# A change to a kernel

A Trainium2 kernel in Tile. Each change is traced through the code before it is run; then its result is given, and at the end why.

## The inputs

From the reference program:

~~~python
kernel_name = 'mk_conv_preact_d2_conv_nhwc64_2f6f09'
~~~

The reference program's inputs, by name, type and shape:

~~~text
x: float32 [1, 512, 512, 64]
L0_conv_sequence_mask: int32 [1, 512]
L0_conv_norm_w: float32 [64]
L0_conv_norm_b: float32 [64]
L0_conv_left_w: float32 [64, 64]
L0_conv_left_b: float32 [64]
L0_conv_right_w: float32 [64, 64]
L0_conv_right_b: float32 [64]
L0_conv_lgate_w: float32 [64, 64]
L0_conv_lgate_b: float32 [64]
L0_conv_rgate_w: float32 [64, 64]
L0_conv_rgate_b: float32 [64]
L0_conv_ogate_w: float32 [64, 64]
L0_conv_ogate_b: float32 [64]
L0_conv_onorm_w: float32 [64]
L0_conv_onorm_b: float32 [64]
L0_conv_out_w: float32 [64, 64]
L0_conv_out_b: float32 [64]
L1_conv_w_real: float32 [64, 64, 12, 12]
L1_conv_w_imag: float32 [64, 64, 12, 12]
~~~

## The kernel

This version passes the check below. Parts that the changes do not touch are left out, as marked.

~~~python
from contextlib import ExitStack
import numpy as np
import concourse.bass as bass
import concourse.tile as tile
from concourse import mybir
from concourse._compat import with_exitstack
F32 = mybir.dt.float32
I32 = mybir.dt.int32
AF = mybir.ActivationFunctionType
ALU = mybir.AluOpType
AX = mybir.AxisListType
PSUM = bass.MemoryType.PSUM
DRAM = bass.MemoryType.DRAM
P = 128
N = 512
C = 64
S = 4
HALF = N // 2
RB = 8
NB = N // RB
U = RB // 2
G = 32
MODES = 12
M2 = 2 * MODES
EPS = 1e-5
JC = 32
NJ = N // JC
K = 2 * P
# ... lines 29 to 32 left out
def conv_preact_kernel(ctx: ExitStack, tc: tile.TileContext, t: dict):
    nc = tc.nc
    x, out = t["x"], t["out"]
    const = ctx.enter_context(tc.tile_pool(name="const", bufs=1))
    dram = ctx.enter_context(tc.tile_pool(name="dram", bufs=1, space=DRAM))
# ... lines 38 to 41 left out
    mask_i32 = const.tile([P, 4], I32, name="mask_i32")
    nc.sync.dma_start(mask_i32, t["sequence_mask"].rearrange("o (b p) -> p (o b)", p=P))
    def load_const(name, shape):
        c = const.tile(shape, F32, name=name)
        nc.scalar.dma_start(c, t[name])
        return c
    rank_p = const.tile([P, 4], F32, name="rank_p")
    slot_t = const.tile([P, 4, 2 + M2], F32, name="slot_t")
    slot_row = const.tile([1, N], I32, name="slot_row")
    src_i = const.tile([P, 4, NJ], I32, name="src_i")
    few_i = const.tile([P, NJ // 2], F32, name="few_i")
    n_i = const.tile([1, 1], I32, name="n_i")
    with tc.tile_pool(name="ix", bufs=1) as xp, tc.tile_pool(
        name="ixp", bufs=1, space=PSUM
    ) as xps, tc.manual_schedule():
        def load_here(queue, name, shape):
            c = xp.tile(shape, F32, name=name)
            queue.dma_start(c, t[name])
            return c
        table = load_here(nc.scalar, "c_table", [P, 4, 2 + M2])
# ... lines 62 to 65 left out
        center = load_const("c_center", [P, P])
# ... lines 67 to 70 left out
        nc.sync.dma_start(few_i, t["c_iota"][:, : NJ // 2])
# ... lines 72 to 75 left out
        nc.tensor.matmul(cum_ps[:, 0:4], tri, valid, start=True, stop=True)
        nc.tensor.matmul(cum_ps[:, 4:8], ones, valid, start=True, stop=True)
        cum = xp.tile([P, 8], F32, name="cum")
        nc.vector.tensor_copy(cum, cum_ps)
        for b in range(1, 4):
            nc.vector.tensor_add(cum[:, 4 + b : 5 + b], cum[:, 4 + b : 5 + b], cum[:, 3 + b : 4 + b])
        nc.vector.tensor_add(cum[:, 1:4], cum[:, 1:4], cum[:, 4:7])
        nc.vector.tensor_copy(n_i, cum[0:1, 7:8])
        rest = xp.tile([P, 4], F32, name="rest")
        nc.vector.scalar_tensor_tensor(rest, table[:, :, 0], cum[:, 7:8], cum[:, 0:4], ALU.add, ALU.subtract)
        d = xp.tile([P, 4], F32, name="rank_d")
        nc.vector.scalar_tensor_tensor(d, cum[:, 0:4], -1.0, rest, ALU.add, ALU.subtract)
        nc.vector.tensor_mul(d, d, valid)
        nc.vector.tensor_add(rank_p, d, rest)
        hot = xp.tile([P, 4, N], F32, name="hot")
        def mark(sb):
            for b in range(4):
                one = slice(sb * P, (sb + 1) * P)
                nc.vector.tensor_scalar(hot[:, b, one], iota[:, one], rank_p[:, b : b + 1], None, ALU.is_equal)
        mark(0)
        for sb in range(4):
# ... lines 97 to 105 left out
            nc.vector.tensor_scalar(base, slot_t[:, sb, 0:1], float(NJ), None, ALU.mult)
            nc.vector.tensor_scalar(src_i[:, sb, :], iota[:, :NJ], base, None, ALU.add)
# ... lines 108 to 112 left out
        nc.vector.tensor_scalar(slot_row, row_ps, float(K), None, ALU.min)
    weights, biases = {}, {}
    def load_weights(pool, queue):
# ... lines 116 to 121 left out
        loaded = []
# ... lines 123 to 127 left out
        ):
            raw = pool.tile([P, P], F32, name="raw_" + name)
# ... lines 130 to 138 left out
        def make(keep, slots=None):
            with tc.tile_pool(name="wps", bufs=2, space=PSUM) as wps:
                for name, nw, nb, raw, b, k in loaded:
# ... lines 142 to 147 left out
                    weights[name] = home.tile([P, P], F32, name="w_" + name)
# ... lines 149 to 193 left out
    def group_norm_affine(keep, sets, each, name, with_mean=lambda: None, with_variance=lambda ab: None):
# ... lines 195 to 197 left out
        with tc.tile_pool(name="gn_" + name, bufs=1) as gp, tc.tile_pool(
            name="gnp_" + name, bufs=1, space=PSUM
        ) as gps:
# ... lines 201 to 224 left out
            rs = rsqrt(gp, var_ps, 1.0 / n, EPS, [P, groups])
# ... lines 226 to 232 left out
    def spectral(ab2, mode):
        with tc.tile_pool(name="sw", bufs=1) as sw, tc.tile_pool(name="sps", bufs=1, space=PSUM) as sps, tc.tile_pool(
            name="spq", bufs=2, space=PSUM
        ) as spq:
# ... lines 237 to 273 left out
            of = sw.tile([P, MODES, P], F32, name="of")
# ... lines 275 to 283 left out
            for hb in range(4):
                hs = slice(hb * P, (hb + 1) * P)
# ... lines 286 to 296 left out
    def general(gc):
        lr_d = dram.tile([2, 2, C, N, HALF], F32, name="lr_d")
        gate_d = dram.tile([2, C, N, HALF], F32, name="gate_d")
        tri_d = dram.tile([2, C, N, HALF], F32, name="tri_d")
# ... lines 301 to 304 left out
        with tc.tile_pool(name="wprep", bufs=1) as wp:
# ... lines 306 to 311 left out
        with tc.tile_pool(name="mprep", bufs=1) as mp:
# ... lines 313 to 317 left out
            mk = mp.tile([P, 4], I32, name="mk")
# ... lines 319 to 331 left out
        with tc.tile_pool(name="st1", bufs=1) as sp:
            stats = sp.tile([P, G, NCH, 6], F32, name="stats1")
            with tc.tile_pool(name="st1x", bufs=3) as xp:
# ... lines 335 to 350 left out
        def layer_norm_sums(ps_pool, sq_pool, var, u, src):
            cps = ps_pool.tile([P, N], F32, name="center_ps", tag="a")
            nc.tensor.matmul(cps, center, src, start=True, stop=True)
            sq = sq_pool.tile([P, N], F32, name="sq")
# ... lines 355 to 357 left out
        def layer_norm_rstd(pool, var):
# ... lines 359 to 362 left out
            rs = pool.tile([P, U * 4 * 2], F32, name="ln_rs")
# ... lines 364 to 374 left out
        with tc.tile_pool(name="bx", bufs=3) as xp, tc.tile_pool(name="bg", bufs=3) as gp, tc.tile_pool(
            name="bw", bufs=3
        ) as wk, tc.tile_pool(name="bo", bufs=2) as op, tc.tile_pool(name="bpa", bufs=3, space=PSUM) as pa, tc.tile_pool(
            name="bpv", bufs=1, space=PSUM
        ) as pv, tc.tile_pool(name="bpp", bufs=4, space=PSUM) as pp:
# ... lines 380 to 412 left out
                    nc.tensor.matmul(ops, weights["ogate"], xn, start=True, stop=True)
# ... lines 414 to 425 left out
        with tc.tile_pool(name="cin", bufs=3) as ip, tc.tile_pool(name="cout", bufs=3) as op, tc.tile_pool(
            name="cps", bufs=6, space=PSUM
        ) as pp:
# ... lines 429 to 453 left out
        with tc.tile_pool(name="st2", bufs=1) as sp:
            stats = sp.tile([P, G, NB, 6], F32, name="stats2")
            with tc.tile_pool(name="dx", bufs=3) as xp, tc.tile_pool(name="dt", bufs=3) as tp, tc.tile_pool(
# ... lines 457 to 506 left out
        with tc.tile_pool(name="ex", bufs=4) as xp, tc.tile_pool(name="ei", bufs=4) as ip, tc.tile_pool(
            name="eps", bufs=6, space=PSUM
        ) as pp:
            for q in range(NB):
                xt = xp.tile([P, RB, S, C], F32, name="ex_t")
                flat = xt.rearrange("p h s c -> p h (s c)")
# ... lines 513 to 520 left out
    def compact(fc):
        left_d = dram.tile([C, K, K], F32, name="left_d")
        right_d = dram.tile([C, K, K], F32, name="right_d")
        u_d = dram.tile([P, K + 1, 2, C], F32, name="u_d")
        modes_d = dram.tile([N, M2, C], F32, name="modes_d")
        tri_d = dram.tile([C, K, K], F32, name="tri_d")
        tiles = x.rearrange("o h (k j) c -> (o h k) (j c)", k=NJ)
# ... lines 528 to 534 left out
        def gather(dst, src, idx, r, jc):
            nc.gpsimd.indirect_dma_start(
                out=dst, out_offset=None, in_=src, in_offset=bass.IndirectOffsetOnAxis(ap=idx[:, r, jc : jc + 1], axis=0)
            )
        def slots_of(engine, jc, first=0, last=JC):
            regs = []
            for k in range(first, last, 16):
                _, some = nc.values_load_multi_w_load_instructions(
                    slot_row[0:1, jc * JC + k : jc * JC + min(k + 16, last)], engines=(engine,), min_val=0, max_val=K,
                    skip_runtime_bounds_check_because="a rank is not negative, and the minimum with K was taken",
                )
                regs += some
            return regs
        with tc.tile_pool(name="xc", bufs=1) as cp:
            xc = cp.tile([P, K + 1, 2, C], F32, name="xc")
            with tc.tile_pool(name="f1", bufs=1) as sp, tc.tile_pool(name="f1x", bufs=2) as xp, tc.tile_pool(
                name="f1y", bufs=4
            ) as yp, tc.tile_pool(name="f1p", bufs=6, space=PSUM) as pt, tc.manual_schedule():
# ... lines 553 to 566 left out
                for jc in range(NJ):
                    if jc % quarter == 0:
                        stats = sp.tile([P, 1, 16 * quarter, 6], F32, name="stats1c")
                    for r in range(4):
                        flat = xgs[jc][1][r].rearrange("p j c -> p (j c)")
# ... lines 572 to 590 left out
            with tc.tile_pool(name="fn", bufs=2) as np_, tc.tile_pool(name="fw", bufs=2) as wk, tc.tile_pool(
                name="fr", bufs=3
            ) as rp, tc.tile_pool(name="fg", bufs=1) as sp, tc.tile_pool(name="fo", bufs=5) as op, tc.tile_pool(
                name="fpt", bufs=2, space=PSUM
            ) as pt, tc.tile_pool(name="fpc", bufs=1, space=PSUM) as pc, tc.tile_pool(
                name="fpp", bufs=1, space=PSUM
            ) as pp, tc.manual_schedule():
                groups = K // 4
                totals, rss, rbs, xns, todo = {}, {}, {}, {}, []
# ... lines 600 to 608 left out
                def centered(q):
                    cps = pc.tile([P, 8, C], F32, name="cc_ps")
                    for i in range(4):
                        nc.tensor.matmul(
                            cps[:, 2 * i : 2 * i + 2, :], gts(q)[:, i * P : (i + 1) * P], center, start=True, stop=True
                        )
                    sq = wk.tile([P, 8, C], F32, name="sqc")
                    nc.scalar.activation(sq, cps, AF.Square)
                    k, n = divmod(q, QB)
                    if n == 0:
                        totals[k] = rp.tile([P, QB * 8], F32, name="total")
                    return sq, totals[k][:, 8 * n : 8 * n + 8]
                def factors(k):
# ... lines 622 to 647 left out
                for q in range(-lead - 1, groups):
# ... lines 649 to 662 left out
                    if live(lead):
                        sq, total = centered(q + lead)
# ... lines 665 to 679 left out
                    if live(0):
                        for side, dst in enumerate((left_d, right_d)):
                            nc.sync.dma_start(
                                dst[:, 4 * q : 4 * q + 4, :].rearrange("c j k -> c (j k)"),
                                res[side * C : (side + 1) * C].rearrange("c j r k -> c (j r k)"),
                            )
        rows_of = {}
        with tc.tile_pool(name="rb", bufs=2) as rp, tc.tile_pool(name="rbp", bufs=2, space=PSUM) as rps:
            for name in ("ogate", "out"):
                wide = rp.tile([P, P], F32, name="wide_" + name, tag="wide")
                nc.vector.tensor_copy(wide, biases[name].to_broadcast([P, P]))
                ps = rps.tile([P, C], F32, name="row_" + name, tag="row")
                nc.tensor.matmul(ps, wide, ident[:, :C], start=True, stop=True)
                rows_of[name] = fc.tile([P, C], F32, name="bias_row_" + name)
                nc.vector.tensor_copy(rows_of[name], ps)
        nc.gpsimd.dma_start(u_d[:, K, 0, :], rows_of["out"])
        nc.gpsimd.dma_start(u_d[:, K, 1, :], rows_of["out"])
        center_x = fc.tile([P, P], F32, name="center_x")
        gate_x = fc.tile([P, P], F32, name="gate_x")
        nc.vector.tensor_scalar(center_x, center, ab1[:, 0:1], None, ALU.mult)
        nc.vector.tensor_scalar(gate_x, weights["ogate"], ab1[:, 0:1], None, ALU.mult)
        with tc.tile_pool(name="tri", bufs=1) as trp:
            places = trp.tile([P, K * 2 * C], F32, name="places")
            dst_i = fc.tile([P, 4, NJ // 2], I32, name="dst_i")
            base = fc.tile([P, 4], F32, name="dst_base")
            nc.vector.tensor_scalar(base, rank_p, float(NJ // 2), None, ALU.mult)
            for b in range(4):
                nc.vector.tensor_scalar(dst_i[:, b, :], few_i, base[:, b : b + 1], None, ALU.add)
            mask_s = fc.tile([P, K], F32, name="mask_s")
            mask_own = fc.tile([P, 2], F32, name="mask_own")
            with tc.tile_pool(name="mk", bufs=1) as mk, tc.tile_pool(name="mkp", bufs=1, space=PSUM) as mps:
                mask_ps = mps.tile([P, K], F32, name="mask_ps")
                for b in range(2):
                    wide = mk.tile([P, P], F32, name=f"wide{b}")
                    nc.vector.tensor_copy(wide, slot_t[:, b, 1:2].to_broadcast([P, P]))
                    nc.tensor.matmul(mask_ps[:, b * P : (b + 1) * P], wide, ident, start=True, stop=True)
                nc.vector.tensor_copy(mask_s, mask_ps)
                own = mk.tile([P, 2, P], F32, name="own")
                nc.vector.tensor_mul(
# ... lines 719 to 724 stand in the diff
                name="tpo", bufs=3, space=PSUM
            ) as ps_o, tc.manual_schedule():
                raws, turned_c, sides_c = {}, {}, {}
                def load_sides(c):
                    for name, src in (("left", left_d), ("right", right_d)):
                        raws[name, c] = ip.tile([P, 2, K], F32, name=name + "_raw")
                        nc.sync.dma_start(raws[name, c], src[c].rearrange("(p b) k -> p b k", b=2))
                def turn_sides(c):
                    for name in ("left", "right"):
                        raw = raws.pop((name, c))
                        tps = turned_c[name, c] = ps_t.tile([P, 2, K], F32, name="side_ps")
                        for kb in range(2):
                            for b in range(2):
                                nc.tensor.transpose(
                                    tps[:, kb, b * P : (b + 1) * P], raw[:, b, kb * P : (kb + 1) * P], ident
                                )
                def keep_sides(c):
                    lt = tp.tile([P, 2, K], F32, name="left_t")
                    nc.vector.tensor_copy(lt, turned_c.pop(("left", c)))
                    rt = tp.tile([P, 2, K], F32, name="right_t")
                    tps = turned_c.pop(("right", c))
# ... lines 746 to 751 left out
                def product(c):
                    lt, rt = sides_c.pop(c)
                    ps = ps_o.tile([P, 2, K], F32, name="tri_c_ps")
# ... lines 755 to 757 left out
                                ps[:, b, :], lt[:, kb, b * P : (b + 1) * P], rt[:, kb, :], start=(kb == 0), stop=(kb == 1)
                            )
                    out_t = op.tile([P, 2, K], F32, name="tri_t")
                    for b in range(2):
                        nc.vector.scalar_tensor_tensor(
# ... lines 763 to 768 stand in the diff
                    if c + 2 < C:
                        turn_sides(c + 2)
                    if 0 <= c + 1 < C:
                        keep_sides(c + 1)
                    if c >= 0:
# ... lines 774 to 785 stand in the diff
                nc.scalar.dma_start(col_basis, t["c_table"][:, :, 2:])
                turn = lp.tile([P, P], F32, name="turn")
                nc.scalar.dma_start(turn, t["c_turn"])
                last_basis = lp.tile([P, 8, M2], F32, name="last_basis")
                nc.scalar.dma_start(last_basis, t["c_last_basis"])
                last_mask = lp.tile([P, M2], F32, name="last_mask")
# ... lines 792 to 800 stand in the diff
                def columns(h, pool):
                    q = P if h < 3 else P - JC
                    by = modes_t.rearrange("p (m k) c -> p m (k c)", k=2)
                    ps = pool.tile([P, 4, P], F32, name="t_ps").rearrange("p i k -> p (i k)")[:, : MODES * M2]
                    ps = ps.rearrange("p (m n) -> p m n", m=MODES)
# ... lines 806 to 810 left out
                def fetch(h):
                    q = P if h < 3 else P - JC
                    (nc.scalar if h == 3 else nc.sync).dma_start(modes_t[:q], modes_d[h * P : h * P + q])
                spread_e = places[:, 7 * 64 * C - 8 * 2 * MODES * M2 : 7 * 64 * C]
                spread_e = spread_e.rearrange("p (j k m n) -> p j k m n", j=8, k=2, m=MODES)
                def prepare(some):
                    for i in some:
                        nc.scalar.mul(spread_e[:, :, i // MODES, i % MODES, :], last_basis, last_mask[:, i : i + 1])
                free = 3 * 64 * C + C * MODES * MODES
                buffers = [place(7)[:, JC:], places[:, free : free + JC * C].rearrange("p (n c) -> p n c", c=C)]
                buffers += [place(2)[:, r * JC : (r + 1) * JC] for r in range(2)]
                ranked = [h.rearrange("s (k j) c -> (s k) (j c)", k=NJ // 2) for h in x1_h]
                tiles_left = [(jc, b) for jc in range(NJ) for b in range(4)]
                fetched = {}
                def fetch_rows(i):
                    jc, b = tiles_left[i]
                    fetched[jc, b] = buffers[i % AHEAD]
                    gather(fetched[jc, b].rearrange("p j c -> p (j c)"), ranked[jc // 8], dst_i, b, jc % 8)
# ... lines 829 to 871 stand in the diff
                            nc.tensor.transpose(tps[:, i, :], flat[:, o : o + P], ident)
                        xts[s] = tp.tile([P, 4, P], F32, name="xt_c")
                        nc.scalar.activation(xts[s], tps, AF.Identity, bias=ab1[:, 2:3])
                    def times(pool, name, s, w):
                        ps = pool.tile([P, 8, C], F32, name=name)
# ... lines 877 to 908 stand in the diff
                            totals[k % 2][:, 8 * (n - 1) : 8 * (n + 1)], sqs.pop(s // 2), AX.X, ALU.add
                        )
                    def root(k):
                        rss[k] = small.tile([P, SIZE * 8], F32, name="rs_n")
                        nc.scalar.activation(rss[k], totals[k % 2], AF.Sqrt, bias=eps, scale=1.0 / C)
                    def load(k, r):
                        jc, half = units[k]
# ... lines 916 to 925 stand in the diff
                            u = us[jc][:, 16 * (c % 2) : 16 * (c % 2) + 16, c // 2, :]
                        else:
                            u = rows_of["out"].unsqueeze(1).to_broadcast([P, 16, C])
                        nc.gpsimd.tensor_mul(zs[k, c], zs[k, c], u)
                    def added(k, c):
                        xr = x_of(k)[:, 16 * c : 16 * c + 16, :]
                        nc.gpsimd.tensor_add(xr, xr, zs.pop((k, c)))
                    def finished():
                        z = zs.pop((last, 3))
                        made = [ps_c.tile([P, 8, C], F32, name="c_ps") for _ in range(2)]
                        for i, ps in enumerate(made):
                            u = bias_ps["out"].unsqueeze(1).to_broadcast([P, 8, C])
                            nc.vector.tensor_mul(ps, z[:, 8 * i : 8 * i + 8, :], u)
                        for i, ps in enumerate(made):
                            xr = x_of(last)[:, 48 + 8 * i : 56 + 8 * i, :]
                            nc.vector.tensor_add(xr, xr, ps)
                    def store(k, r):
                        jc, half = units[k]
                        b = 2 * half + r
                        nc.sync.dma_start(
                            x1_h[jc // 8][b * P : (b + 1) * P, (jc % 8) * JC : (jc % 8 + 1) * JC, :].rearrange("p j c -> p (j c)"),
                            x_of(k)[:, r * JC : (r + 1) * JC].rearrange("p j c -> p (j c)"),
                        )
                    def transform(k, r):
                        jc, half = units[k]
                        if k % 2 == 0 and r == 0:
                            fs[jc] = ps_f.tile([P, N], F32, name="f_ps")
                        for g in range(4):
                            o = r * JC + 8 * g
                            nc.tensor.matmul(
                                fs[jc][32 * g : 32 * g + 32, :], hb[:, 2 * half + r, :],
                                x_of(k)[:, o : o + 8, :].rearrange("p j c -> p (j c)"),
                                start=(k % 2 == 0 and r == 0), stop=(k % 2 == 1 and r == 1), tile_position=(0, 32 * g),
                            )
                    def save(jc):
                        ft = places[:, 7 * 64 * C + M2 * C : 7 * 64 * C + 32 * C].rearrange("p (j c) -> p j c", c=C)
                        nc.scalar.copy(ft.rearrange("p j c -> p (j c)"), fs.pop(jc))
                        if jc == NJ - 1:
                            ps = ends[0].rearrange("p m n -> p (m n)")
                            for j in range(8):
                                for k in range(2):
                                    e = spread_e[:, j, k].rearrange("p m n -> p (m n)")
                                    nc.tensor.matmul(
                                        ps[k * C : (k + 1) * C], ft[:, j, :], e,
                                        start=False, stop=(j == 7), tile_position=(0, k * C),
                                    )
                            return
                        for g in range(4):
                            o = jc * JC + 8 * g
                            queue = nc.scalar if jc == NJ - 2 else nc.sync
                            queue.dma_start(modes_d[o : o + 8].rearrange("j m c -> m j c"), ft[32 * g : 32 * g + M2])
                    def statistics(k, groups):
                        if k % 4 == 0 and 0 in groups:
                            st[k // 4] = s1.tile([P, G, 4, 6], F32, name="stats2c", bufs=2)
                        for g in groups:
                            nc.vector.bn_stats(st[k // 4][:, g, k % 4, :], x_of(k)[:, :, 2 * g : 2 * g + 2])
                    def join_means(i):
                        means, m2, n, _ = chunks(sets, st[i])
                        nc.vector.tensor_reduce(sum_ps[0], means, AX.X, ALU.add)
                        nc.vector.tensor_reduce(sum_ps[1], m2, AX.X, ALU.add)
                        less_mean(means, sum_ps[0], n)
                    def join_squares(i):
                        means = chunks(sets, st[i])[0]
                        nc.scalar.activation(means, means, AF.Square)
                        nc.scalar.copy(sets[0][:, :, i], sum_ps[0])
                    def join_rest(i):
                        means, _, _, count = chunks(sets, st[i])
                        between = s1.tile([P, G], F32, name="between")
                        nc.vector.tensor_reduce(between, means, AX.X, ALU.add)
# ... lines 995 to 1111 stand in the diff
                                nc.sync.dma_start(
                                    wide[part * C : (part + 1) * C, o], t[name][:, o].rearrange("c o m n -> c o (m n)")
                                )
                with tc.tile_pool(name="lq", bufs=1) as qp, tc.tile_pool(name="lx0", bufs=1) as xp0, tc.tile_pool(
                    name="lx1", bufs=1
                ) as xp1, tc.tile_pool(name="lx2", bufs=1) as xp2:
                    xps = (xp0, xp1, xp2)
                    picks = qp.tile([P, MODES, 3 * 36], F32, name="picks")
                    for i, xp in enumerate(xps):
                        buffers += [xp.tile([P, JC, C], F32, name=f"lx_t{i}_{j}") for j in range((2, 2, 1)[i])]
                        if i > 0:
                            buffers += [place(i - 1)[:, r * JC : (r + 1) * JC] for r in range(2)]
                    spare = places[:, 7 * 64 * C - 8 * 2 * MODES * M2 : 7 * 64 * C]
                    buffers += [spare[:, i * JC * C : (i + 1) * JC * C].rearrange("p (n c) -> p n c", c=C) for i in range(2)]
# ... lines 1126 to 1135 left out
                    with tc.tile_pool(name="sps", bufs=1, space=PSUM) as sps:
# ... lines 1137 to 1144 left out
                        def join_modes(ab):
                            nc.vector.tensor_add(v[:, 0], sums[:, :, :MODES], turned[:, :, MODES:])
                            nc.vector.tensor_sub(v[:, 1], turned[:, :, :MODES], sums[:, :, MODES:])
                            for k in range(2):
                                h = slice(k * C, (k + 1) * C)
                                one = v[h, k, 0, 0:1]
# ... lines 1151 to 1178 left out
                    def back_columns(jb, pq, pt, first):
                        it = parts[:, jb // 2, : 256 * 16].rearrange("p (j o) -> p j o", o=16)
                        for g2 in range(2):
# ... lines 1182 to 1190 left out
                            for i in range(2):
                                g = 2 * g2 + i
                                src = pair[i].rearrange("p m k o -> p (m k) o")
                                for k, q in enumerate(qs):
                                    dst = q[:, :, 6 * g : 6 * g + 6].rearrange("p o r -> p r o")
# ... lines 1196 to 1200 left out
                        for o4 in range(4):
# ... lines 1202 to 1205 left out
                            dst = it[:, (jb % 2) * P : (jb % 2 + 1) * P, 4 * o4 : 4 * o4 + 4].rearrange("p j o -> p o j")
# ... lines 1207 to 1210 left out
                    with tc.tile_pool(name="lpq0", bufs=4, space=PSUM) as pq, tc.tile_pool(
# ... lines 1212 to 1214 left out
                    with tc.tile_pool(name="lpq", bufs=2, space=PSUM) as pq, tc.tile_pool(
                        name="lpt", bufs=2, space=PSUM
                    ) as pt, tc.tile_pool(name="lps", bufs=4, space=PSUM) as pp:
# ... lines 1218 to 1243 left out
    with tc.If(rows_with_mask < K + 1) as few:
        with tc.tile_pool(name="fconst", bufs=1) as fc:
            compact(fc)
    with few.Else():
        with tc.tile_pool(name="gconst", bufs=1) as gc:
            general(gc)
def _constants():
    half = np.arange(P) // C
# ... lines 1252 to 1311 left out
~~~

## The check

Each version is built for the chip and then run in the instruction-level simulator with its race detector on. The run must end, and the outputs must be finite and agree with the reference within bounds. A version can fail by a data race, a semaphore race, a deadlock, NaN or inf, wrong values, a read of memory that it has not written, or a refusal by the build. The simulator fills memory that was never written with NaN and refuses most reads of bytes that still belong to an earlier tile. Tile gives a tile its slot at its first write; tiles of one tag take their slots in the order in which the code first writes them, while other ready work may be reordered; a deadlock over slots is found when the kernel is built.

## Change 1, to the kernel above

~~~diff
--- before.py
+++ after.py
@@ -719,6 +719,25 @@
                     own, mask_s.rearrange("p (q b) -> p b q", b=2), ident.unsqueeze(1).to_broadcast([P, 2, P])
                 )
                 nc.vector.tensor_reduce(mask_own, own, AX.X, ALU.add)
+            SIZE = 8
+            LEAD = 13
+            EARLY = 15
+            RING = 5
+            PARTS = K * 2 // 64
+            units = [(jc, half) for jc in range(NJ) for half in ((1, 0) if jc < NJ - 1 else (0, 1))]
+            line = [0, "p0", "p1", "p2"]
+            for k in range(1, len(units)):
+                line.append(k)
+                if k % 2 == 1 and k > 1 and 2 + k // 2 < PARTS:
+                    line.append(f"p{2 + k // 2}")
+            parts_at = {int(one[1:]): i for i, one in enumerate(line) if isinstance(one, str)}
+            at = {one: i for i, one in enumerate(line) if not isinstance(one, str)}
+            part_of = {i: q for q, i in parts_at.items()}
+            unit_of = {i: k for k, i in at.items()}
+            total_g = len(line) * SIZE
+            order = (0, 1, 3, 4, 2)
+            def place(i):
+                return places[:, i * 64 * C : (i + 1) * 64 * C].rearrange("p (n c) -> p n c", c=C)
             with tc.tile_pool(name="ti", bufs=5) as ip, tc.tile_pool(name="tt", bufs=3) as tp, tc.tile_pool(
                 name="to", bufs=4
             ) as op, tc.tile_pool(name="tpt", bufs=5, space=PSUM) as ps_t, tc.tile_pool(
@@ -763,6 +782,11 @@
                             out_t[:, b], ps[:, b, :], mask_own[:, b : b + 1], mask_s, ALU.mult, ALU.mult
                         )
                     nc.sync.dma_start(tri_d[c].rearrange("(p b) i -> p b i", b=2), out_t)
+                def load_first(r):
+                    jc, half = units[0]
+                    dst = place(order[0])[:, r * JC : (r + 1) * JC].rearrange("p j c -> p (j c)")
+                    nc.vector.memset(dst[:, :1], 0.0)
+                    gather(dst, tiles, src_i, 2 * half + r, jc)
                 for c in range(4):
                     load_sides(c)
                 for c in range(-2, C):
@@ -774,12 +798,8 @@
                         product(c)
                     if 4 <= c + 6 < C:
                         load_sides(c + 6)
-            SIZE = 8
-            LEAD = 13
-            RING = 5
-            first = K * 2 // 64
-            units = [(jc, half) for jc in range(NJ) for half in ((1, 0) if jc < NJ - 1 else (0, 1))]
-            total_g = (first + len(units)) * SIZE
+                    if c in (C // 2, 3 * C // 4):
+                        load_first(c // (3 * C // 4))
             with tc.manual_schedule(), tc.tile_pool(name="late", bufs=1) as lp:
                 sets = chunk_sets(lp, 8)
                 col_basis = lp.tile([P, 4, M2], F32, name="col_basis")
@@ -792,9 +812,6 @@
                 nc.scalar.dma_start(last_mask, t["c_last_mask"])
                 sums = lp.tile([P, MODES, M2], F32, name="sums")
                 nc.vector.memset(sums, 0.0)
-                order = (0, 1, 3, 4, 2)
-                def place(i):
-                    return places[:, i * 64 * C : (i + 1) * 64 * C].rearrange("p (n c) -> p n c", c=C)
                 wide = places[:, 3 * 64 * C : 3 * 64 * C + C * MODES * MODES].rearrange("p (a b) -> p a b", a=C)
                 parts = wide.rearrange("p a b -> p (a b)").rearrange("p (k f) -> p k f", k=2)
                 modes_t = places[:, 7 * 64 * C : 7 * 64 * C + M2 * C].rearrange("p (m c) -> p m c", c=C)
@@ -829,43 +846,38 @@
                 ends = []
                 transposed = ExitStack()
                 ps_t = transposed.enter_context(tc.tile_pool(name="np_t", bufs=2, space=PSUM))
-                with tc.tile_pool(name="np_x", bufs=LEAD + 2) as tp, tc.tile_pool(name="np_q", bufs=2) as sqp, tc.tile_pool(
+                with tc.tile_pool(name="np_x", bufs=EARLY + 2) as tp, tc.tile_pool(name="np_q", bufs=2) as sqp, tc.tile_pool(
                     name="np_s", bufs=3
                 ) as small, tc.tile_pool(name="oz", bufs=4) as zp, tc.tile_pool(
                     name="o1", bufs=1
-                ) as s1, tc.tile_pool(name="np_n", bufs=1, space=PSUM) as ps_n, tc.tile_pool(name="opf", bufs=1, space=PSUM) as ps_f, ExitStack() as products:
-                    ps_y = products.enter_context(tc.tile_pool(name="np_b", bufs=2, space=PSUM))
-                    ps_c = ps_w = None
-                    both = lp.tile([P, P], F32, name="both")
-                    for h in range(2):
-                        hs = slice(h * C, (h + 1) * C)
-                        nc.vector.tensor_copy(both[hs, :C], center[hs, hs])
-                        nc.vector.tensor_copy(both[hs, C:], weights["out"][hs, hs])
+                ) as s1, tc.tile_pool(name="np_n", bufs=1, space=PSUM) as ps_n, tc.tile_pool(
+                    name="opf", bufs=1, space=PSUM
+                ) as ps_f, tc.tile_pool(name="np_c", bufs=2, space=PSUM) as ps_c, tc.tile_pool(
+                    name="np_w", bufs=2, space=PSUM
+                ) as ps_w:
                     scratch = ps_n.tile([P, 4, P], F32, name="scratch")
                     sum_ps = [scratch[:, 3, i * G : (i + 1) * G] for i in range(2)]
                     bias_ps = {"out": scratch[:, 2, :C], "ogate": scratch[:, 2, C:]}
                     for name, ps in bias_ps.items():
                         nc.vector.tensor_copy(ps, rows_of[name])
                     totals = [scratch[:, i, : SIZE * 8] for i in range(2)]
-                    factors = [scratch[:, i, SIZE * 8 :] for i in range(2)]
                     eps = lp.tile([P, 1], F32, name="eps")
                     nc.vector.memset(eps, EPS)
                     xts, rss, sqs, us, zs, fs, st = {}, {}, {}, {}, {}, {}, {}
                     last = len(units) - 1
-                    products_t = [place(6).rearrange("p n c -> p (n c)")[:, i * 2 * N : (i + 1) * 2 * N] for i in range(4)]
                     def x_of(k):
                         return place(order[k % RING])
-                    def load_product(q):
+                    def load_product(s):
+                        xts[s] = tp.tile([P, 4, P], F32, name="xt_c")
+                        o = (part_of[s // SIZE] * SIZE + s % SIZE) // 2 * 4 * N + s % 2 * N
                         for h in range(2):
                             nc.sync.dma_start(
-                                products_t[q % 4][h * C : (h + 1) * C],
-                                tri_d.rearrange("c j i -> c (j i)")[:, (2 * q + h) * 2 * N : (2 * q + h + 1) * 2 * N],
+                                xts[s][h * C : (h + 1) * C].rearrange("p i k -> p (i k)"),
+                                tri_d.rearrange("c j i -> c (j i)")[:, o + 2 * h * N : o + (2 * h + 1) * N],
                             )
                     def transpose(s):
                         k, n = divmod(s, SIZE)
-                        if k < first:
-                            return
-                        flat = x_of(k - first).rearrange("p n c -> p (n c)")
+                        flat = x_of(unit_of[k]).rearrange("p n c -> p (n c)")
                         tps = ps_t.tile([P, 4, P], F32, name="t_ps")
                         for i in range(4):
                             o = (8 * n + 2 * i) * C
@@ -877,32 +889,14 @@
                         for i in range(4):
                             nc.tensor.matmul(ps[:, 2 * i : 2 * i + 2, :], xts[s][:, i, :], w, start=True, stop=True)
                         return ps
-                    def centered(s):
-                        if s >= first * SIZE:
-                            return times(ps_c, "c_ps", s, center_x)
-                        ps = ps_y.tile([P, 2, 4, P], F32, name="y_ps")
-                        q, e = divmod(s, 2)
-                        of = products_t[q % 4][:, e * N : (e + 1) * N].rearrange("p (i k) -> p i k", i=4)
-                        for i in range(4):
-                            for h in range(2):
-                                hs = slice(h * C, (h + 1) * C)
-                                nc.tensor.matmul(ps[:, h, i, :], of[hs, i, :], both[hs], start=True, stop=True)
-                        xts[s] = tp.tile([P, 4, P], F32, name="xt_c")
-                        return ps
-                    def raw(s):
-                        return xts[s].rearrange("p h (i c) -> p (h i) c", c=C).rearrange("p (h i) c -> p h i c", h=2)
-                    def of_pair(t, e):
-                        return t.rearrange("p (h e i) c -> p h e i c", h=2, e=2)[:, :, e]
+                    def in_pair(t, e):
+                        return t.rearrange("p (h e i) c -> p e i h c", h=2, e=2)[:, e]
                     def squared(s, cps):
                         n = s % SIZE
                         if n % 2 == 0:
                             sqs[s // 2] = sqp.tile([P, 16, C], F32, name="sq_c")
                         sq = sqs[s // 2][:, 8 * (n % 2) : 8 * (n % 2) + 8, :]
-                        if s >= first * SIZE:
-                            nc.scalar.activation(sq, cps, AF.Square)
-                        else:
-                            nc.scalar.activation(of_pair(sqs[s // 2], n % 2), cps[:, :, :, :C], AF.Square)
-                            nc.scalar.copy(raw(s), cps[:, :, :, C:])
+                        nc.scalar.activation(sq, cps, AF.Square)
                     def summed(s):
                         k, n = divmod(s, SIZE)
                         nc.vector.tensor_reduce(
@@ -916,10 +910,16 @@
                         gather(
                             x_of(k)[:, r * JC : (r + 1) * JC].rearrange("p j c -> p (j c)"), tiles, src_i, 2 * half + r, jc
                         )
-                    def load_u(jc):
+                    waiting = []
+                    def plan_u(jc):
+                        def some(k, regs=[]):
+                            if k % 16 == 0:
+                                regs[:] = slots_of(mybir.EngineType.SP, jc, k, k + 16)
+                            for j in range(k, k + 2):
+                                slot = regs[j % 16]
+                                nc.sync.dma_start(us[jc][:, j], u_d[:, bass.ds(slot, 1)].rearrange("p o r c -> p (o r) c"))
                         us[jc] = place(5 + jc % 2).rearrange("p (j r) c -> p j r c", r=2)
-                        for j, slot in enumerate(slots_of(mybir.EngineType.SP, jc)):
-                            nc.sync.dma_start(us[jc][:, j], u_d[:, bass.ds(slot, 1)].rearrange("p o r c -> p (o r) c"))
+                        waiting.extend(lambda k=k: some(k) for k in range(0, JC, 2))
                     def gated(k, c):
                         jc, half = units[k]
                         if half == 0:
@@ -995,117 +995,117 @@
                         nc.vector.scalar_tensor_tensor(
                             sets[1][:, :, i], sum_ps[1], 1.0 / count, between, ALU.mult, ALU.add
                         )
-                    loaded = 0
+                    loads = {}
+                    for u in range(1, len(units)):
+                        at_k = max(at[u] - 3, at[u - 5] + 2 if u >= 5 else 0)
+                        loads[at_k * SIZE + 3], loads[at_k * SIZE + 6] = (u, 0), (u, 1)
+                    assert len(loads) == 2 * len(units) - 2
+                    plans = {}
+                    for jc in range(NJ):
+                        after = [parts_at[min(jc, PARTS - 1)]] + [at[units.index((jc - 2, 0))] for _ in range(jc >= 2)]
+                        plans.setdefault((max(after) + 1) * SIZE + 4, []).append(jc)
                     for s in range(-LEAD, total_g + 2 * SIZE):
                         k, n = divmod(s, SIZE)
-                        v = k - first
+                        v = unit_of.get(k, last + k - len(line) + 1 if k >= len(line) else None)
+                        by_age = [unit_of.get(k - i) for i in range(3)]
                         def held(i):
-                            return 0 <= v - i < len(units)
-                        while loaded < K // 8 and 2 * loaded - LEAD - 5 <= s:
-                            load_product(loaded)
-                            loaded += 1
-                        if s + LEAD < total_g:
+                            return by_age[i] is not None
+                        if (s + EARLY) // SIZE in part_of:
+                            load_product(s + EARLY)
+                        if (s + LEAD) // SIZE in unit_of:
                             transpose(s + LEAD)
                         wps = cps = None
-                        if s + LEAD - 1 == first * SIZE:
-                            products.close()
-                            ps_c = products.enter_context(tc.tile_pool(name="np_c", bufs=2, space=PSUM))
-                            ps_w = products.enter_context(tc.tile_pool(name="np_w", bufs=2, space=PSUM))
                         if 0 <= s < total_g:
-                            wps = raw(s) if k < first else times(ps_w, "w_ps", s, gate_x)
+                            wps = times(ps_w, "w_ps", s, gate_x if k in unit_of else weights["out"])
                             del xts[s]
                         if 0 <= s + LEAD - 1 < total_g:
-                            cps = centered(s + LEAD - 1)
+                            one = center_x if (s + LEAD - 1) // SIZE in unit_of else center
+                            cps = times(ps_c, "c_ps", s + LEAD - 1, one)
                         if n in (0, 4) and held(1):
-                            transform(v - 1, n // 4)
+                            transform(by_age[1], n // 4)
                         if n % 2 == 0:
                             i, c = (0, n // 2 - 1) if n >= 2 else (1, 3)
                             if held(i):
-                                nc.scalar.activation(zs[v - i, c], zs[v - i, c], AF.Sigmoid)
-                        if n == 5 and 0 <= k + 1 < first + len(units):
+                                nc.scalar.activation(zs[by_age[i], c], zs[by_age[i], c], AF.Sigmoid)
+                        if n == 5 and 0 <= k + 1 < len(line):
                             root(k + 1)
                         if cps is not None:
                             squared(s + LEAD - 1, cps)
-                        if n == 5 and held(1) and v % 2 == 0:
-                            save(units[v - 1][0])
-                        if n == 3 and held(2) and v % 4 == 1:
-                            join_squares(v // 4 - 1)
+                        if n == 5 and held(1) and by_age[1] % 2 == 1:
+                            save(units[by_age[1]][0])
+                        joined = held(2) and by_age[2] % 4 == 3
+                        if n == 3 and joined:
+                            join_squares(by_age[2] // 4)
                         if n % 2 == 1:
                             i, c = (0, (n - 3) // 2) if n >= 3 else (1, 3)
-                            if held(i) and (v - i, c) != (last, 3):
-                                gated(v - i, c)
+                            if held(i) and (by_age[i], c) != (last, 3):
+                                gated(by_age[i], c)
                             elif held(i):
                                 finished()
                         else:
                             i, c = (0, (n - 4) // 2) if n >= 4 else (1, 2 + n // 2)
-                            if held(i) and (v - i, c) != (last, 3):
-                                added(v - i, c)
-                        if 0 <= v + 3 < len(units):
-                            if n == 3:
-                                load(v + 3, 0)
-                            if n == 6:
-                                load(v + 3, 1)
+                            if held(i) and (by_age[i], c) != (last, 3):
+                                added(by_age[i], c)
+                        if s in loads:
+                            load(*loads[s])
                         if (v, n) in ((last - 2, 3), (last - 1, 3), (last, 3)):
                             fetch_rows(len(fetched))
                         if v == last and 2 <= n < 6:
                             prepare(range(6 * n - 12, 6 * n - 6))
                         if n >= 3 and held(1):
-                            statistics(v - 1, range(4 * (n - 3), 4 * (n - 2)))
+                            statistics(by_age[1], range(4 * (n - 3), 4 * (n - 2)))
                         if n < 3 and held(2):
-                            statistics(v - 2, range(4 * (n + 5), 4 * (n + 6)))
-                        if held(2) and v % 4 == 1:
+                            statistics(by_age[2], range(4 * (n + 5), 4 * (n + 6)))
+                        if joined:
                             if n == 2:
-                                join_means(v // 4 - 1)
+                                join_means(by_age[2] // 4)
                             if n == 4:
-                                join_rest(v // 4 - 1)
+                                join_rest(by_age[2] // 4)
                         if 0 <= s + LEAD - 2 < total_g and (s + LEAD - 2) % 2 == 1:
                             summed(s + LEAD - 2)
                         if n == 7 and k + 1 in rss:
-                            nc.vector.reciprocal(factors[(k + 1) % 2] if k + 1 < first else rss[k + 1], rss[k + 1])
+                            nc.vector.reciprocal(rss[k + 1], rss[k + 1])
                         if wps is not None:
                             c, odd = divmod(n, 2)
                             if not odd:
                                 z = zp.tile([P, 16, C], F32, name="z_t")
-                            if k < first:
-                                rs = factors[k % 2][:, 16 * c : 16 * c + 16].rearrange("p (h e i) -> p h e i", h=2, e=2)
-                                rs = rs[:, :, odd].unsqueeze(3).to_broadcast([P, 2, 4, C])
-                                nc.vector.tensor_mul(of_pair(z, odd), wps, rs)
+                            rs = rss[k][:, 8 * n : 8 * n + 8]
+                            if k in part_of:
+                                rs = rs.rearrange("p (i h) -> p i h", h=2).unsqueeze(3).to_broadcast([P, 4, 2, C])
+                                nc.vector.tensor_mul(in_pair(z, odd), wps.rearrange("p (i h) c -> p i h c", h=2), rs)
                             else:
-                                rs = rss[k][:, 8 * n : 8 * n + 8].unsqueeze(2).to_broadcast([P, 8, C])
-                                nc.vector.tensor_mul(z[:, 8 * odd : 8 * odd + 8, :], wps, rs)
-                            if odd:
-                                if k < first:
-                                    bias = rows_of["out"].unsqueeze(1).to_broadcast([P, 16, C])
-                                    nc.gpsimd.tensor_add(z, z, bias)
-                                else:
-                                    nc.vector.tensor_add(z, z, bias_ps["ogate"].unsqueeze(1).to_broadcast([P, 16, C]))
-                                if k < first:
-                                    j = JC * k + 8 * c
-                                    nc.sync.dma_start(
-                                        u_d[:, j : j + 8].rearrange("p j r c -> p (j r c)"), z.rearrange("p n c -> p (n c)")
-                                    )
-                                else:
-                                    zs[v, c] = z
+                                nc.vector.tensor_mul(
+                                    z[:, 8 * odd : 8 * odd + 8, :], wps, rs.unsqueeze(2).to_broadcast([P, 8, C])
+                                )
+                            if odd and k in part_of:
+                                nc.gpsimd.tensor_add(z, z, rows_of["out"].unsqueeze(1).to_broadcast([P, 16, C]))
+                                j = JC * part_of[k] + 8 * c
+                                nc.sync.dma_start(
+                                    u_d[:, j : j + 8].rearrange("p j r c -> p (j r c)"), z.rearrange("p n c -> p (n c)")
+                                )
+                            elif odd:
+                                nc.vector.tensor_add(z, z, bias_ps["ogate"].unsqueeze(1).to_broadcast([P, 16, C]))
+                                zs[v, c] = z
                         if n == 7 and held(0) and v < last:
                             store(v, 0)
-                        if n == 3 and held(1) and v - 1 < last:
-                            store(v - 1, 1)
-                        if n == 6 and v - 1 == last:
+                        if n == 3 and held(1) and by_age[1] < last:
+                            store(by_age[1], 1)
+                        if n == 6 and by_age[1] == last:
                             for r in range(2):
                                 store(last, r)
-                        if s == first * SIZE:
-                            load_u(0)
-                        if n == 4 and v % 2 == 0 and 0 <= v < len(units) - 2:
-                            load_u(v // 2 + 1)
-                        if n == 6 and v % 8 == 0 and 0 < v < len(units):
+                        for jc in plans.get(s, ()):
+                            plan_u(jc)
+                        if waiting:
+                            waiting.pop(0)()
+                        if n == 6 and held(0) and v % 8 == 0 and v > 0:
                             fetch(v // 8 - 1)
-                        if n == 6 and v % 8 == 3 and 8 < v < len(units):
+                        if n == 6 and held(0) and v % 8 == 3 and v > 8:
                             columns(v // 8 - 1, ps_t)
                         if (v, n) == (last, 2):
                             fetch(3)
                         if (v, n) == (last, 7):
                             ends.append(columns(3, ps_t))
-                        i = s - (first + last - 1) * SIZE - 3
+                        i = s - (len(line) - 2) * SIZE - 3
                         if 0 <= i < 8:
                             o = slice(i * C // 8, (i + 1) * C // 8)
                             for part, name in enumerate(("w_real", "w_imag")):
~~~

### Trace

**1. Hunks in order.**
- Hunk 1 adds `line`, `at`, `part_of`, `unit_of`, `EARLY=15`, and moves `order` and `place` up.
- Hunks 2 and 3 add `load_first`: unit 0 is gathered into `place(0)` at c=32 and c=48 of the product loop.
- Hunk 4 drops the old definitions of `order` and `place`.
- Hunk 5: `np_x` goes from 15 to 17 buffers. PSUM pools `np_c` and `np_w` are open from the start. `both`, `factors` and `products_t` go. `load_product(s)` fills an `xt_c` tile directly.
- Hunk 6 removes `centered` and adds `in_pair`.
- Hunk 7 turns `load_u` into `plan_u`, two columns per step through `waiting`.
- Hunk 8 rewrites the main loop with `by_age`, `loads` and `plans`.

**2. The line.** PARTS = 512//64 = 8, with 32 units. The line is 0,p0,p1,p2,1,2,3,p3,4,5,p4,6,7,p5,8,9,p6,10,11,p7,12..31, which is 40 entries. So at[1]=4, at[3]=6, at[5]=9, at[11]=18, at[12]=20, at[31]=39, and total_g=320.

**3. Unit 0.** Who writes `place(0)` before transpose(0) at s=-13? `load_first` does: 32//48=0 and 48//48=1, so r=0 and r=1, with `units[0]`=(0,1) and index blocks 2 and 3. `loads` starts at u=1, so nothing gathers it twice. `memset` and `gather` overlap in `places`, an ordinary tracked write after write. No product-phase line shown uses `places`.

**4. Ring of five.** Values of at_k are 1,2,3,5,6,8,9,11,12,14,15, then u+5 from u=12: 17..36. All differ, so the assert on 62 keys holds. Unit u overwrites unit u-5. That unit's last reader is `statistics(by_age[2], ...)` at n=0..2 of line at+2, and the gather comes at n=3 or later of at+2 at the earliest. u=17: max(22, at[12]+2=22) gives s=179, while the statistics end at s=178. Unit 1 is loaded at s=11 and 14, and transposed from s=19. Both sides hold.

**5. `xt_c` slots.** At step s a part tile s+15 is allocated, and older tiles s..s+14 may be live: 16 in all. Where a unit gives way to a part the order is p0,u6,p1,u7, which spreads the live tiles over up to two more positions. With 16 live at most, one of the 17 slots is free even so. Each load waits on PE work of a past step, so SP and PE form no cycle.

**6. PSUM.** `np_t` 2, `np_n` 1, `opf` 1, `np_c` 2 and `np_w` 2 make 8 banks. Each [P,8,64] tile is 2 KiB, one bank, and every matmul writes 128 columns of it. The open `fs` group has its own bank, so `first_mm` clears of other groups do not reach its bits; the Trainium skill's PSUM page gives the zero region as one bank.

**7. Part layout.** The old offset was q·2048 + h·1024 + e·512. The new one is `o` = q·2048 + e·512, plus 2hN = h·1024, with length N. They match. Output column 2i+h holds half h. `in_pair` maps it to z index h·8+e·4+i, and tri row h·4+e·2+i//2 with block i%2 is the same (j r) index. `rs` uses (i h), the order of the squares. Shapes are [P,4,2,C] on all three operands. `center` and `weights["out"]` replace diagonal blocks of themselves. `gate_x` and `center_x`, built from such matrices, already go through `times` on column pairs, so block-diagonal form fits.

**8. Root timing.** The totals of line k+1 finish at s=8k+4, in `summed(8k+15)`. `root` is at n=5, `reciprocal` at n=7, and first use at the next n=0. Without `factors`, `rss` holds the reciprocal in SBUF for every line; three buffers cover two live lines.

**9. u into `us`.** Plans start at 20, 28, 44, 68, 92, 116, 140, 164, 180, ..., 292. jc=0 pops at s=20..35. Unit 1 reads columns 0..15 at s=35 (loaded by 27) and 16..31 at s=37. jc=1 pops at 36..51 and unit 3 reads from 51 and 53. jc=15 pops at 292..307; unit 30 reads from 307 (columns up to 15 loaded by 299) and 309. Overwrites: jc=2 writes `place(5)` from s=52, after unit 1's last read at s=41. jc=15 writes `place(6)` from 292, after unit 27's last read at 289. SP keeps 16 registers at a time, from a fresh `regs` list per plan.

**10. Are the rows in `u_d` written by then?** jc waits only for part min(jc,7). Valid columns have rank cum-1 ≤ j, so their part is ready. Invalid columns take `rest` = table + total − cum. If the table holds j, the rank is n plus the earlier invalid columns, which may exceed j and stay below 256. With a scattered mask and n<256, column block 0 could then read part 6 or 7 before it exists. With a prefix mask the rank equals j, and with exactly 256 valid rows every invalid rank clips to K, written by the gpsimd DMA. The mask values, the table contents and the lines making `row_ps` are left out, so this stays open, a real exposure but not a shown failure.

**11. Late accesses.** w_real/w_imag start at s=38·8+3=307, after unit 28's statistics at 306 and unit 29's u read at 305. `columns` and `fetch` keep their unit conditions; save(3) at line 13 precedes fetch(0) at line 14. `joined` puts `join_means` after the n=2 statistics. `v` may be None only where it meets an equality or stands behind `held(0)`.

**12. Space.** Printed pools, `late` apart: 131072 + 34816 + 8192 + 768 + 16384 + 6144 + 128 = 197504 bytes, against about 212992 usable. Growth is 4096 − 512. The constants are partly left out, so the total cannot be formed. The margin of about 15 KiB must hold roughly that much of constants, `late` included, a second exposure.

**13. Weighing.** Ring, tile slots, PSUM and part layout close on printed lines. The riskiest new access is the early `u_d[:, bass.ds(slot, 1)]`, closed for valid columns by `parts_at[min(jc, PARTS - 1)]` and dependent on the mask for invalid ones. If it breaks, NaN would be the sign. The expectation leans to a pass, with modest confidence.

Verdict before the run: it passes the check (chance of passing: 60 in 100).

### Result

The version produced NaN or inf.

~~~text
NonfiniteError: u_d_203 has 16384 nan elements, 100%
~~~

## Trying a fix

Step 10 found it: 16384 is P·2·C, one whole `u_d[:, bass.ds(slot, 1)]`, all NaN. An invalid column ranked from n up to K−1 likely names a later part's row. Sending every rank not below n to row K supplies a written row.

~~~diff
--- before.py
+++ after.py
@@ -111,5 +111,7 @@
                 row_ps[:, b * P : (b + 1) * P], rank_p[:, b : b + 1], ident, start=True, stop=True
             )
-        nc.vector.tensor_scalar(slot_row, row_ps, float(K), None, ALU.min)
+        unranked = xp.tile([1, N], F32, name="unranked")
+        nc.vector.tensor_scalar(unranked, row_ps, cum[0:1, 7:8], float(K), ALU.is_ge, ALU.mult)
+        nc.vector.scalar_tensor_tensor(slot_row, row_ps, float(K), unranked, ALU.min, ALU.max)
     weights, biases = {}, {}
     def load_weights(pool, queue):
~~~

Valid columns keep ranks below n, covered by their plan's part; invalid ones read row K, filled early with `rows_of["out"]`. Masked products are likely zero, so the values should agree. The new tile takes 2 KiB in the short-lived `ix` pool. The risks are left-out lines: that `row_ps` holds plain ranks and `cum` still holds n, and a later fault hidden by this one. Chance of passing: 82 in 100.

The patched version produced NaN or inf.

~~~text
NonfiniteError: xc_ps_5625 has 65536 nan elements, 100%
~~~

### A second try, on top of the first

The `u_d` message is gone, so the first cause held, but its patch fell short. `xc_ps` is named on no printed line; 65536 is P·4·P, one full PSUM bank. Likely the left-out lines of the `f1` pools scatter columns into `xc` through `slots_of`, hence `slot_row`, and later lines transpose `xc` into `xc_ps`. Sending invalid columns to K at that early point leaves slots n to K−1 of `xc` unwritten; a transpose by `ident` takes their NaN along into the result. The repair has to keep plain ranks while `xc` is filled and substitute K before `plan_u` reads. Rewriting `slot_row` in the `rb` block, after the `xc` pool has closed, does both, and its scratch tiles end with that block.

~~~diff
--- before.py
+++ after.py
@@ -111,7 +111,5 @@
                 row_ps[:, b * P : (b + 1) * P], rank_p[:, b : b + 1], ident, start=True, stop=True
             )
-        unranked = xp.tile([1, N], F32, name="unranked")
-        nc.vector.tensor_scalar(unranked, row_ps, cum[0:1, 7:8], float(K), ALU.is_ge, ALU.mult)
-        nc.vector.scalar_tensor_tensor(slot_row, row_ps, float(K), unranked, ALU.min, ALU.max)
+        nc.vector.tensor_scalar(slot_row, row_ps, float(K), None, ALU.min)
     weights, biases = {}, {}
     def load_weights(pool, queue):
@@ -688,4 +686,11 @@
         rows_of = {}
         with tc.tile_pool(name="rb", bufs=2) as rp, tc.tile_pool(name="rbp", bufs=2, space=PSUM) as rps:
+            n_f = rp.tile([P, 1], F32, name="n_f")
+            nc.vector.tensor_copy(n_f[0:1], n_i)
+            row_f = rp.tile([1, N], F32, name="row_f")
+            nc.vector.tensor_copy(row_f, slot_row)
+            unranked = rp.tile([1, N], F32, name="unranked")
+            nc.vector.tensor_scalar(unranked, row_f, n_f[0:1], float(K), ALU.is_ge, ALU.mult)
+            nc.vector.scalar_tensor_tensor(slot_row, row_f, float(K), unranked, ALU.min, ALU.max)
             for name in ("ogate", "out"):
                 wide = rp.tile([P, P], F32, name="wide_" + name, tag="wide")
~~~

The `f1` block sees the ranks it had before, so `xc` fills as in the first run, which got as far as `u_d`. `plan_u` then sees K for every rank not below n, and that row is written early. The scratch tiles end before `places` exists. The risks are a left-out later use of `slot_row`, a masked slot whose value differs from the bias row, and the space total; they weigh little. Chance of passing: 85 in 100.

The patched version passed the check.

The run confirms the second patch: `plan_u` reads row K for ranks from n up, and every early load stays where the change put it. It was not run on a chip. The second try took the missing `u_d` message as a sign that the first cause held, which it was not: that run ended at `xc_ps`, likely before any load of `u_d`. Only the passing run bears the cause out. That the `f1` block scatters by `slot_row` was a guess at left-out lines, which the pass fits but does not prove. The patch cures the fault and gives up no part of the change, only plain ranks in `slot_row` after the `rb` block. A second row read only by `plan_u` should also do, though it was not run.

## Why change 1 failed

A load through a runtime index needs its row stored first, whichever entry holds the index. The old `load_u(0)` at `s == first * SIZE` came after every part's stores, which protected invalid columns too. If the `f1` block fills `xc` by `slot_row`, as guessed, that row itself may be narrowed only after the block. A chip would be harmed: the load is issued before the store, fetches whatever DRAM held, and `gated` multiplies by it.

The trace in hindsight. Step 10 asked the right question and derived the right ranks, then closed with "a real exposure but not a shown failure". Step 13 ranked it only as riskiest and leaned to a pass. What went unchecked was how little it takes to fail. Step 9 already had the numbers: group 0 loads at s=20..35, while step 2 puts p3 at line 7, so its first store comes at s=57. Under the scattered mask and the table of j that step 10 considered, the first invalid column has rank n, so with that column in group 0 any n from 96 to 255 suffices. Step 10 named parts 6 and 7, and parts 3 to 7 are all unwritten then.

The removed condition `s == first * SIZE` should have been listed as a lost ordering of loads after stores. The mask values are not printed, so certainty was not available, but nothing printed restricted the mask to a prefix. Step 12's space exposure did not stop this version from building, and the patched version passed with the same pools plus small tiles in `rb`.

The first try changed `slot_row` at its source without asking who else reads it. `slots_of` is defined before the `f1` block and reads that same row, which was a printed hint that an earlier user might exist.

To carry over. When loads through a runtime index move from after all the writes to between them, bound the index for every entry, masked ones included, against what is written at that step. A bound proved for the valid entries does not cover the rest. Before changing the index itself, find every other reader of it.
